# A change to a kernel

A Trainium2 kernel in raw Bass. Each change is traced through the code before it is run; then its result is given, and at the end why.

## The inputs

From the reference program:

~~~python
kernel_name = 'mk_seq_postln_d1_jaxref_r4_667b9b'
~~~

The reference program's inputs, by name, type and shape:

~~~text
L0_attn_hidden_states: float32 [4, 2048, 256]
L0_attn_Wq: float32 [256, 256]
L0_attn_Wk: float32 [256, 256]
L0_attn_Wv: float32 [256, 256]
L0_attn_Wb: float32 [4, 256]
L0_attn_conv_q: float32 [256, 4]
L0_attn_conv_k: float32 [256, 4]
L0_attn_conv_v: float32 [256, 4]
L0_attn_fir_s: float32 [4, 64, 3]
L0_attn_fir_m: float32 [4, 64, 15]
L0_attn_fir_l: float32 [4, 64, 63]
L0_attn_gate_w: float32 [4, 5, 256]
L0_attn_gate_b: float32 [4, 5]
L0_attn_log_temp: float32 [4, 1]
L0_attn_eps_param: float32 [4, 1]
L0_attn_norm_w: float32 [64]
L0_attn_Wo: float32 [256, 256]
L0_ffn_w1_w: float32 [1024, 256]
L0_ffn_w1_s: float32 [1024]
L0_ffn_w2_w: float32 [1024, 256]
L0_ffn_w2_s: float32 [1024]
L0_ffn_h1_w: float32 [1024, 1024]
L0_ffn_h1_s: float32 [1024]
L0_ffn_h2_w: float32 [1024, 1024]
L0_ffn_h2_s: float32 [1024]
L0_ffn_w3_w: float32 [256, 1024]
L0_ffn_w3_s: float32 [256]
~~~

## The kernel

This version passes the check below. Parts that the changes do not touch are left out, as marked.

~~~python
import concourse.bass as bass
from concourse import mybir
from contextlib import ExitStack
f32 = mybir.dt.float32
f32r = mybir.dt.float32r
i32 = mybir.dt.int32
ALU = mybir.AluOpType
ACT = mybir.ActivationFunctionType
AX = mybir.AxisListType
P = 128
BATCH, SEQ, D, HEADS = 4, 2048, 256, 4
DK = D // HEADS
KT = D // P
STEPS = SEQ // P
TOK = BATCH * P
CONV = 4
HALO = CONV - 1
XW = P + HALO
FIRS = (3, 15, 63)
NF = len(FIRS)
WIN = 64
FIRPAD = 3 * WIN
FCH = 8
CH = 32
NQ = P // CH
BH = BATCH * KT
NS = 2 * BH
GRP = STEPS * NS
SLOTS = GRP * NQ // P
# ... lines 30 to 39 stand in the diff
    def __init__(self, nc, sems):
        self.nc, self.ctx, self.sems = nc, ExitStack(), sems
    def sb(self, name, shape, dt=f32):
        return self.ctx.enter_context(self.nc.sbuf_tensor(name, shape, dt))
    def ps(self, name, shape):
        return self.ctx.enter_context(self.nc.psum_tensor(name, shape, f32))
    def sem(self, name):
        return self.sems.enter_context(self.nc.semaphore(name))
    def pair(self, name):
        return [self.sem(f"{name}{i}") for i in range(2)]
# ... lines 50 to 53 left out
    return bass.AP(tensor=ap.tensor, offset=ap.offset, ap=[*ap.ap, [0, n]])
def bcast_mid(ap, n):
    return bass.AP(tensor=ap.tensor, offset=ap.offset, ap=[ap.ap[0], [0, n], *ap.ap[1:]])
def project(nc, sems, io, keep):
    st = Stage(nc, sems)
    with st.ctx:
        w_qkv = st.sb("w_qkv", [P, KT, 3 * D])
        w_gate = st.sb("w_gate", [P, KT, NGATE + HEADS])
        taps = st.sb("taps", [P, 3 * KT, CONV])
        zero = st.sb("zero", [WIN, BATCH, D])
# ... lines 64 to 70 stand in the diff
        vrev = [st.sb(f"vrev{i}", [P, BATCH, D]) for i in range(2)]
# ... lines 72 to 79 stand in the diff
        zeroed = st.sem("p1_zeroed")
        zero_stored = st.sem("p1_zero_stored")
        xt_ready = st.pair("p1_xt_ready")
        proj_ready, tap_done = st.sem("p1_proj_ready"), st.sem("p1_tap_done")
        conv_step, conv_done, silu_done = st.sem("p1_conv_step"), st.sem("p1_conv_done"), st.sem("p1_silu_done")
        sq_done = st.sem("p1_sq_done")
        diag_ready, ktok_ready, vtok_ready, small_ready = (st.sem(f"p1_{n}_ready") for n in ("diag", "ktok", "vtok", "small"))
        diag_out, ktok_out, vtok_out, small_out = (st.sem(f"p1_{n}_out") for n in ("diag", "ktok", "vtok", "small"))
        qk_stored, k_stored, v_stored, r_stored = (st.pair(f"p1_{n}_stored") for n in ("qk", "k", "v", "r"))
        rev_done, vrev_ready, vrev_out = st.sem("p1_rev_done"), st.sem("p1_vrev_ready"), st.sem("p1_vrev_out")
        NL = 4
        CB = 3 * KT
        with nc.Block() as block:
            @block.sync
            def _(sp):
                sp.dma_start(const[:, :], io["const"]).then_inc(loaded, 16)
                sp.dma_start(w_qkv[:, :, :], io["w_qkv"]).then_inc(loaded, 16)
                sp.dma_start(w_gate[:, :, :], io["w_gate"]).then_inc(loaded, 16)
# ... lines 98 to 110 stand in the diff
                    sp.dma_start(io["vr_s"][:, bass.ds(t * -P + (SEQ - P), P), :].rearrange("b p d -> p b d"),
                                 vrev[p][:, :, :]).then_inc(r_stored[p], 16)
                load(0, 0)
                load(1, 1)
                sp.wait_ge(zeroed, 1)
# ... lines 116 to 126 stand in the diff
                    sp.wait_ge(v_stored[p], 8 * STEPS + 16)
                    sp.wait_ge(r_stored[p], 8 * STEPS + 16)
                sp.wait_ge(zero_stored, 16)
# ... lines 130 to 205 stand in the diff
                def silu(t, p, cb):
                    act.wait_ge(conv_done, t * CB + cb + 3)
                    nc.scalar.activation(yT[p][:, cb, :].rearrange("p (b n) -> p b n", b=BATCH),
                                         acc[cb % 3][:, :, :], ACT.Silu).then_inc(silu_done, 1)
# ... lines 210 to 306 stand in the diff
        prm = st.sb("prm", [P, NGATE + 2 * HEADS])
        itemp = st.sb("itemp", [P, HEADS])
        eps = st.sb("eps", [P, HEADS])
        slope = st.sb("slope", [P, HEADS])
        half = st.sb("half", [P, STEPS * BATCH, HEADS])
        lg = st.sb("lg", [P, STEPS * BATCH, HEADS, 5])
        mx = st.sb("mx", [P, STEPS * BATCH * HEADS])
        beta = st.sb("beta", [P, STEPS * BATCH, HEADS])
        ssk = st.sb("ssk", [P, STEPS * BATCH, HEADS])
        gam = st.sb("gam", [P, STEPS, 2, BH])
# ... lines 317 to 323 stand in the diff
        lgf = lg[:, :, :, :].rearrange("p t h f -> p (t h) f")
        blocks = gdiag[:, :, :].rearrange("p t (s j) -> p (t s) j", j=CH)
        def streams(ap):
            return ap.rearrange("p (t b) (k r) -> p t r (b k)", t=STEPS, r=2)
        prm_in, exps, roots = st.sem("p2_prm_in"), st.sem("p2_exps"), st.sem("p2_roots")
# ... lines 329 to 335 stand in the diff
                src = io["prm"]
                sp.dma_start(prm[:, :], bass.AP(tensor=src.tensor, offset=0, ap=[[0, P], [1, NGATE + 2 * HEADS]])).then_inc(prm_in, 16)
                sp.wait_ge(diag_scaled, 1)
                sp.dma_start(io["a_s"], blocks).then_inc(diag_stored, 16)
                sp.wait_ge(diag_stored, 16)
                for q in range(NQ):
                    for g in range(GRP // P):
                        sp.dma_start(tri[:, q * (GRP // P) + g, :, :],
                                     io["a_s"][q * CH:q * CH + CH, g * P:g * P + P, :].rearrange("i g j -> g i j")
                                     ).then_inc(tri_in, 16)
                sp.wait_ge(inv_done, GRP // P)
                for name, buf in (("t_s", inv), ("d_s", tri)):
                    if buf is tri:
                        sp.wait_ge(turned, 1)
                    for q in range(NQ):
                        for g in range(GRP // P):
                            sp.dma_start(io[name][q * CH:q * CH + CH, g * P:g * P + P, :].rearrange("j g i -> g j i"),
                                         buf[:, q * (GRP // P) + g, :, :]).then_inc(inv_stored, 16)
                sp.wait_ge(inv_stored, 16 * 2 * SLOTS)
            @block.scalar
            def _(act):
                act.wait_ge(prm_in, 16)
                nc.scalar.activation(itemp[:, :], prm[:, NGATE:NGATE + HEADS], ACT.Exp, scale=-1.0).then_inc(exps, 1)
                nc.scalar.activation(beta[:, :, :], raw[:, :, NGATE:NGATE + HEADS], ACT.Exp, scale=-1.0).then_inc(exps, 1)
                act.wait_ge(to_exp, 1)
                nc.scalar.activation(lgf, lgf, ACT.Exp).then_inc(exps, 1)
                act.wait_ge(to_root, 1)
                nc.scalar.activation(scales[:, 0, :, :].rearrange("p t (b h) -> p (t b) h", b=BATCH), ssk[:, :, :], ACT.Sqrt)
                nc.scalar.activation(rq[:, :, :], rq[:, :, :], ACT.Sqrt).then_inc(roots, 1)
                act.wait_ge(inv_done, GRP // P)
                nc.scalar.activation(tri[:, :, :, :], inv[:, :, :, :].rearrange("p s c i -> p s i c"), ACT.Copy).then_inc(turned, 1)
            @block.vector
            def _(dve):
                n = [0]
                def link(ins):
                    n[0] += 1
                    ins.then_inc(chain, 1)
# ... lines 373 to 379 stand in the diff
                dve.wait_ge(exps, 1)
                link(nc.vector.tensor_tensor(lg[:, :, :, :], lg[:, :, :, :],
                                             bcast(bcast_mid(itemp[:, :], NT), 5), ALU.mult))
                link(nc.vector.tensor_reduce(mx[:, :], lgf, AX.X, ALU.max))
                nc.vector.tensor_tensor(lgf, lgf, bcast(mx[:, :], 5), ALU.subtract).then_inc(to_exp, 1)
                link(nc.vector.tensor_scalar(eps[:, :], prm[:, NGATE + HEADS:NGATE + 2 * HEADS], 0.0, 0.2, ALU.max, ALU.min))
                link(nc.vector.tensor_scalar(slope[:, :], eps[:, :], -5.0, 1.0, ALU.mult, ALU.add))
                dve.wait_ge(exps, 2)
                link(nc.vector.tensor_scalar(beta[:, :, :], beta[:, :, :], 1.0, None, ALU.add))
# ... lines 389 to 401 left out
                nc.vector.tensor_tensor(blocks, blocks, bcast_mid(const[:, C_DIAG:C_DIAG + CH], GRP),
                                        ALU.mult).then_inc(diag_scaled, 1)
# ... lines 404 to 409 left out
                dve.wait_ge(tri_in, 16 * SLOTS)
                for i in range(1, CH):
                    pr = prod[:, 0:SLOTS * i * i].rearrange("p (s c j) -> p s c j", s=SLOTS, c=i)
                    a = tri[:, :, i, 0:i]
                    a = bass.AP(tensor=a.tensor, offset=a.offset, ap=[a.ap[0], a.ap[1], [0, i], a.ap[2]])
                    link(nc.vector.tensor_tensor(pr, inv[:, :, 0:i, 0:i], a, ALU.mult))
                    link(nc.vector.tensor_reduce(inv[:, :, 0:i, i:i + 1].rearrange("p s c o -> p s (c o)"), pr, AX.X, ALU.add))
                dve.wait_ge(gam_turned, 1)
                for g in range(GRP // P):
# ... lines 419 to 424 stand in the diff
                for g in range(GRP // P):
                    last = nc.tensor.transpose(gamT[:, g, :], gam[:, :, :, :].rearrange("p t r s -> p (t r s)")[:, g * P:g * P + P],
                                               const[:, C_ID:C_ID + P])
                last.then_inc(gam_turned, 1)
def fir(nc, sems, io, keep):
    st = Stage(nc, sems)
    with st.ctx:
        win = [st.sb(f"win{i}", [P, BATCH, 2 * STEPS, DK]) for i in range(2)]
        toe = [st.sb(f"toe{i}", [P, FCH, NF, WIN]) for i in range(2)]
        mixed = [st.sb(f"mixed{i}", [P, STEPS * BATCH, DK]) for i in range(2)]
        part = [[st.sb(f"part{i}{f}", [P, FCH, STEPS * BATCH]) for f in range(NF)] for i in range(2)]
# ... lines 436 to 441 left out
        conv_ready, scaled = st.sem("p3_conv_ready"), st.sem("p3_scaled")
        two_done, mixed_done = st.sem("p3_two_done"), st.sem("p3_mixed_done")
        mixed_stored = st.pair("p3_mixed_stored")
        with nc.Block() as block:
            @block.sync
            def _(sp):
                def windows(h):
                    for b in range(BATCH):
                        src = io["vr_s"]
# ... lines 451 to 453 left out
                def store(h):
                    sp.wait_ge(mixed_done, (h + 1) * NG + 2)
                    for b in range(BATCH):
                        sp.dma_start(io["mix_s"][:, :, b, h * DK:h * DK + DK].rearrange("t p d -> p t d"),
                                     mixed[h % 2][:, b:NT:BATCH, :]).then_inc(mixed_stored[h % 2], 16)
                for h in range(HEADS):
# ... lines 460 to 462 left out
                    for g in range(NG):
# ... lines 464 to 466 left out
                        src = io["firp"]
# ... lines 468 to 473 left out
                for i in range(2):
                    sp.wait_ge(mixed_stored[i], 16 * BATCH * (HEADS // 2 + 1))
            @block.tensor
            def _(pe):
# ... lines 478 to 493 left out
            def _(dve):
                dve.sem_inc(scaled, 2)
                dve.sem_inc(mixed_done, 2)
                for p in range(2):
                    dve.sem_inc(mixed_stored[p], 16 * BATCH)
                with dve.Fori(0, HEADS // 2) as i:
                    for hp in range(2):
                        h = i * 2 + hp
                        for g in range(NG):
# ... lines 503 to 513 left out
                            nc.vector.tensor_tensor(
                                mixed[hp][:, :, g * FCH:g * FCH + FCH].rearrange("p t c -> p c t"),
                                two[g % 2][:, :, :], part[g % 2][2][:, :, :], ALU.add).then_inc(mixed_done, 1)
            @block.gpsimd
            def _(pool):
                with pool.Fori(0, HEADS // 2) as i:
                    for hp in range(2):
                        h = i * 2 + hp
                        for g in range(NG):
                            n = h * NG + g
                            pool.wait_ge(scaled, n + 3)
                            pool.wait_ge(mixed_done, n + 1)
                            nc.gpsimd.tensor_tensor(two[g % 2][:, :, :], part[g % 2][0][:, :, :], part[g % 2][1][:, :, :],
                                                    ALU.add).then_inc(two_done, 1)
def delta(nc, sems, io, keep):
    st = Stage(nc, sems)
    with st.ctx:
# ... lines 531 to 537 left out
        ktok = [st.sb(f"kt{i}", [P, BATCH, D]) for i in range(2)]
# ... lines 539 to 562 left out
        X = [st.ps(f"X{i}", [P, BH // 2, 2, DK]) for i in range(2)]
        Y = [st.ps(f"Y{i}", [P, BH // 2, 2, DK]) for i in range(2)]
        SI = Y[0][:, :, :, :].rearrange("p s r d -> p (s r) d")
        const, scales = keep["const"], keep["scales"]
        ident = const[:, C_ID:C_ID + P]
# ... lines 568 to 575 left out
        power_set, par_in, wo_done, s_zero, d_zero = (st.sem(f"p4_{n}") for n in ("power_set", "par_in", "wo_done", "s_zero", "d_zero"))
        qk_in, kt_in, vt_in, x_in, mix_in, d_in = (st.pair(f"p4_{n}_in") for n in ("qk", "kt", "vt", "x", "mix", "d"))
        round_ready, dve_out, act_out = st.sem("p4_round_ready"), st.sem("p4_dve_out"), st.sem("p4_act_out")
        x_ready, x_done, y_ready, u_done = (st.sem(f"p4_{n}") for n in ("x_ready", "x_done", "y_ready", "u_done"))
        o_ready, s_ready, s_done, o_done = (st.sem(f"p4_{n}") for n in ("o_ready", "s_ready", "s_done", "o_done"))
        v2_done, direct_done, prep_done = st.sem("p4_v2_done"), st.sem("p4_direct_done"), st.sem("p4_prep_done")
        mixed, sq_done, ss_done, rs_done, on_done, st_done, pool_link = (
            st.sem(f"p4_{n}") for n in ("mixed", "sq_done", "ss_done", "rs_done", "on_done", "st_done", "pool_link"))
# ... lines 584 to 594 left out
        with nc.Block() as block:
            @block.sync
            def _(sp):
                sp.dma_start(wo_raw[:, :, :], io["w_o"]).then_inc(par_in, 16)
                sp.dma_start(norm_w[:, :], io["norm_w"]).then_inc(par_in, 16)
                def load(t, p):
                    sp.dma_start(qk[p][:, :, :], row(io["qk_s"], t)).then_inc(qk_in[p], 16)
                    for q in range(NQ):
                        part = slice(q * CH, q * CH + CH)
                        sp.dma_start(ddiag[p][part, :, part], io["d_s"][part, bass.ds(t * NS, NS), :]).then_inc(d_in[p], 16)
                        sp.dma_start(tdiag[p][part, :, part], io["t_s"][part, bass.ds(t * NS, NS), :]).then_inc(d_in[p], 16)
                    sp.dma_start(vtok[p][:, :, :], io["v_s"][:, bass.ds(t * P, P), :].rearrange("b p d -> p b d")).then_inc(vt_in[p], 16)
                    sp.dma_start(ktok[p][:, :, :], row(io["k_s"], t)).then_inc(kt_in[p], 16)
# ... lines 608 to 616 left out
                def store(t, p):
                    sp.wait_ge(x1_done, t + 1)
                    sp.dma_start(row(io["x1_s"], t), y[p][:, :, :]).then_inc(x1_stored[p], 16)
# ... lines 620 to 641 left out
            def _(pe):
# ... lines 643 to 651 left out
                def run(kinds, seq, t, p, n, tp, dve0, act0):
                    for r, (kind, g, _) in enumerate(seq):
# ... lines 654 to 670 left out
                        par, half = g // 2, g % 2
                        if kind in "KNQABC":
                            for j in range(4):
                                s = half * 4 + j
                                b, hh = s // KT, s % KT
                                c = par * BH + s
                                if kind in "KQ":
                                    rows = slice(64 * par, 64 * par + DK)
# ... lines 679 to 694 left out
                def from_state(t, p):
                    pe.wait_ge(s_done, t * 2 + 2)
                    pe.wait_ge(o_done, t * 2 + 2)
                    for s in range(BH):
                        b, hh = s // KT, s % KT
# ... lines 700 to 711 left out
                def outputs(t, p, n):
                    pe.wait_ge(u_done, t * 2 + 2)
                    for s in range(BH):
                        b, hh = s // KT, s % KT
# ... lines 716 to 723 left out
                    for s in range(BH):
                        b, hh = s // KT, s % KT
# ... lines 726 to 732 left out
                def step(t, p, n, nn, seq, dve0, act0, last_c):
                    rest = (seq, t + 1, 1 - p, nn, t - 1, dve0, act0)
                    from_state(t, p)
                    run("K", *rest)
                    run("T", *rest)
                    pe.wait_ge(dve_out, last_c)
                    solve(t, p)
                    run("N", *rest)
                    run("W", *rest)
                    outputs(t, p, n)
                    run("QABC", *rest)
# ... lines 744 to 768 left out
            def arrived(eng, seq, kind, g, round0):
                r = next(i for i, x in enumerate(seq) if x[:2] == (kind, g))
                eng.wait_ge(round_ready, round0 + r + 1)
                return R[r % 4]
# ... lines 773 to 775 left out
            def _(act):
# ... lines 777 to 782 left out
                def step(t, seq, round0, pre, tail):
                    if tail:
                        copy_rounds("T", seq, round0)
                    for i in range(2):
                        act.wait_ge(y_ready, t * 2 + i + 1)
                        nc.scalar.activation(us[:, 4 * i:4 * i + 4, :, :], Y[i][:, :, :, :], ACT.Copy).then_inc(u_done, 1)
                    if pre:
                        copy_rounds("N", seq, round0)
                    act.wait_ge(mixed, t + 1)
                    nc.scalar.activation(osq[:, :, :, :], o[:, :, :, :], ACT.Square).then_inc(sq_done, 1)
# ... lines 793 to 800 left out
            def _(dve):
# ... lines 802 to 825 left out
                def outputs(t, p):
# ... lines 827 to 832 left out
                    for par in range(2):
                        rows = slice(64 * par, 64 * par + DK)
# ... lines 835 to 871 left out
                def step(t, p, ntail, seq, round0, dve0, pre, tail):
# ... lines 873 to 908 left out
            def _(pool):
# ... lines 910 to 953 left out
def round_weights(nc, sems, io, wr, flag, total):
    st = Stage(nc, sems)
    with st.ctx:
        CW = 2048
        NCH = W_END // CW
        raw = [st.sb(f"wraw{i}", [P, CW]) for i in range(2)]
# ... lines 960 to 966 left out
        with nc.Block() as block:
            @block.sync
            def _(sp):
                for c in range(NCH):
                    if c >= 2:
                        sp.wait_ge(diff_done, c - 1)
                    sp.dma_start(raw[c % 2][:, :], io["ffn_w"][:, c * CW:c * CW + CW]).then_inc(raw_in[c % 2], 16)
                sp.wait_ge(flag_done, 1)
                sp.dma_start(io["flag_s"], flag[:, :]).then_inc(flag_stored, 16)
                sp.wait_ge(flag_stored, 16)
            @block.vector
            def _(dve):
                nc.vector.memset(ones[:, :], 1.0)
                for c in range(NCH):
                    dve.wait_ge(raw_in[c % 2], 16 * (c // 2) + 16)
                    nc.vector.tensor_copy(wr[:, c * CW:c * CW + CW], raw[c % 2][:, :]).then_inc(rounded, 1)
                    dve.wait_ge(rounded, c + 1)
                    if c:
                        dve.wait_ge(worst_done, c)
                    nc.vector.tensor_tensor(diff[:, :], raw[c % 2][:, :], wr[:, c * CW:c * CW + CW].bitcast(f32),
                                            ALU.subtract).then_inc(diff_done, 1)
                    dve.wait_ge(diff_done, c + 1)
                    nc.vector.tensor_reduce(worst[:, c:c + 1], diff[:, :], AX.X, ALU.max,
                                            apply_absolute_value=True).then_inc(worst_done, 1)
                dve.wait_ge(worst_done, NCH)
                nc.vector.tensor_reduce(most[:, :], worst[:, :], AX.X, ALU.max).then_inc(most_done, 1)
            @block.tensor
            def _(pe):
                pe.wait_ge(most_done, 1)
                nc.tensor.matmul(total, most[:, :], ones[:, :], start=True, stop=True).then_inc(total_ready, 1)
            @block.scalar
            def _(act):
                act.wait_ge(total_ready, 1)
                nc.scalar.activation(flag[:, :], total, ACT.Copy).then_inc(flag_done, 1)
def ffn(nc, sems, io, keep):
    outer = Stage(nc, sems)
    with outer.ctx:
# ... lines 1004 to 1017 left out
        ident = keep["const"][:, C_ID:C_ID + P]
# ... lines 1019 to 1046 left out
        with nc.Block() as block:
            @block.sync
            def _(sp):
                sp.dma_start(scol[:, :], io["scol"]).then_inc(par_in, 16)
                src = io["srow"]
                sp.dma_start(srow[:, :], bass.AP(tensor=src.tensor, offset=0, ap=[[0, P], [1, D]])).then_inc(par_in, 16)
                def load(t, p):
                    sp.dma_start(x1[p][:, :, :], row(io["x1_s"], t)).then_inc(x_in[p], 16)
                def store(t, p):
                    sp.wait_ge(out_done, t + 1)
                    sp.dma_start(io["out"][:, bass.ds(t * P, P), :].rearrange("b p d -> p b d"), z[p][:, :, :]).then_inc(out_stored[p], 16)
# ... lines 1058 to 1090 left out
            def _(pe):
                def turn(p, n):
                    pe.wait_ge(x_in[p], n * 16 + 16)
                    for k in range(KT):
                        for b in range(BATCH):
                            last = nc.tensor.transpose(T[:, k, b * P:b * P + P], x1[p][:, b, k * P:k * P + P], ident)
                    last.then_inc(tr_ready, 1)
# ... lines 1098 to 1173 left out
            def _(act):
# ... lines 1175 to 1211 left out
            def _(dve):
                dve.wait_ge(par_in, 32)
                dve.sem_inc(f_ready, F0)
                dve.sem_inc(o_free, 1)
                dve.sem_inc(blk_used, 2)
                for p in range(2):
                    dve.sem_inc(out_stored[p], 16)
# ... lines 1219 to 1228 left out
                def layers(t, general, after_first):
                    for m in range(HT):
# ... lines 1231 to 1235 left out
                        nc.vector.scalar_tensor_tensor(out=dst, in0=B[(2 * m + 1) % 4][:, :], scalar=scol[:, HT + m:HT + m + 1],
                                                       in1=gate[m % 2][:, :], op0=ALU.mult, op1=ALU.mult).then_inc(f_ready, 1)
# ... lines 1238 to 1249 left out
                def tail(t, p, n):
                    def scale():
                        dve.wait_ge(o_ready, t + 1)
                        dve.wait_ge(out_stored[p], n * 16 + 16)
                        nc.vector.tensor_tensor(z[p][:, :, :], O[:, :, :], bcast_mid(srow[:, :], BATCH), ALU.mult).then_inc(o_free, 1)
                    def residual():
                        dve.wait_ge(o_free, t + 2)
                        nc.vector.tensor_tensor(z[p][:, :, :], z[p][:, :, :], x1[p][:, :, :], ALU.add).then_inc(z_done, 1)
# ... lines 1258 to 1292 left out
            def _(pool):
                nc.gpsimd.memset(ln_eps[:, :], LN_EPS)
                nc.gpsimd.memset(power[:, :], -0.5).then_inc(power_set, 1)
                pool.wait_ge(power_set, 1)
                def tail(t):
                    pool.wait_ge(var_done, t + 1)
                    nc.gpsimd.tensor_tensor(rstd[:, :], mv[:, :, 1:2].rearrange("p b o -> p (b o)"), ln_eps[:, :],
                                            ALU.add).then_inc(rs_link, 1)
                    pool.wait_ge(rs_link, t + 1)
                    nc.gpsimd.tensor_tensor(rstd[:, :], rstd[:, :], power[:, :], ALU.pow).then_inc(rstd_done, 1)
                def emit(general):
                    with pool.Fori(0, STEPS) as t:
                        tail(t)
                either(pool, emit)
# ... lines 1307 to 1312 left out
                "const": whole.sb("const", [P, C_END]),
# ... lines 1314 to 1318 left out
                keep["raw"] = early.sb("raw", [P, STEPS * BATCH, NRAW])
                keep["gdiag"] = early.sb("gdiag", [P, 2 * STEPS, BH * CH])
# ... lines 1321 to 1325 left out
def host_layout(np, a):
# ... lines 1327 to 1329 left out
    xt = np.stack([cols[:, :, t * P:t * P + XW] for t in range(STEPS)])
    xt = xt.reshape(STEPS, BATCH, KT, P, XW).transpose(0, 3, 2, 1, 4)
# ... lines 1332 to 1335 left out
    w_qkv = np.concatenate([kmajor(g[n]) for n in ("Wq", "Wk", "Wv")], axis=2)
    w_gate = np.concatenate([kmajor(g["gate_w"].reshape(NGATE, D)), kmajor(g["Wb"])], axis=2)
    taps = np.concatenate([g[n].reshape(KT, P, CONV) for n in ("conv_q", "conv_k", "conv_v")]).transpose(1, 0, 2)
    firp = np.zeros((D, NF, FIRPAD), np.float32)
    for f, (n, k) in enumerate(zip(("fir_s", "fir_m", "fir_l"), FIRS)):
        firp[:, f, WIN - 1:WIN - 1 + k] = g[n].reshape(D, k)[:, ::-1]
    prm = np.concatenate([g["gate_b"].reshape(-1), g["log_temp"].reshape(-1), g["eps_param"].reshape(-1)])[None]
    ffn_w = np.concatenate([kmajor(g[n]).reshape(P, -1) for n in ("w1_w", "w2_w", "h1_w", "h2_w", "w3_w")], axis=1)
    scol = np.concatenate([columns(g[n]) for n in ("w1_s", "w2_s", "h1_s", "h2_s")], axis=1)
    i, j = np.arange(P)[:, None], np.arange(P)[None, :]
    const = np.zeros((P, C_END), np.float32)
    const[:, C_ID:C_ID + P] = i == j
# ... lines 1348 to 1353 stand in the diff
            "norm_w": np.concatenate([g["norm_w"]] * 2)[:, None]}
SCRATCH = {
    "qk_s": (STEPS, P, 2 * KT, TOK),
    "k_s": (STEPS, P, BATCH, D),
    "v_s": (BATCH, SEQ, D),
    "vr_s": (BATCH, SEQ + WIN, D),
    "a_s": (P, GRP, CH),
    "d_s": (P, GRP, CH),
    "t_s": (P, GRP, CH),
# ... lines 1363 to 1366 left out
def kernel(**inputs):
# ... lines 1368 to 1372 left out
    io = {k[3:]: nc.dram_tensor(k, v.shape, f32, kind="ExternalInput").ap() for k, v in arrays.items()}
    for k, shape in SCRATCH.items():
        io[k] = nc.dram_tensor(k, shape, f32).ap()
    io["out"] = nc.dram_tensor("out", (BATCH, SEQ, D), f32, kind="ExternalOutput").ap()
# ... lines 1377 to 1379 left out
~~~

## The check

Each version is built for the chip and then run in the instruction-level simulator with its race detector on. The run must end, and the outputs must be finite and agree with the reference within bounds. A version can fail by a data race, a semaphore race, a deadlock, NaN or inf, wrong values, a read of memory that it has not written, or a refusal by the build. The simulator fills memory that was never written with NaN and refuses most reads of bytes that still belong to an earlier tile. The race detector takes semaphore waits and drains, with what follows from them, as order. Queue order serves between TensorE's matmuls and transposes, except in the row-tile case below; on another engine it does not order a compute instruction's write after an earlier compute instruction's read, whatever the distance. It also counts as data races, when nothing orders them, two engines on one PSUM bank and 32-partition quadrant, reads included; two matmuls from different row tiles of one tiling mode into one bank and quadrant; and two Pool instructions in which different Q7 cores both read or both write the same 16 partitions, the cores being counted from each operand's start partition. A wait on an engine's compute instruction covers its earlier compute instructions. Most reads of SBUF or PSUM bytes last written under another tensor's name are refused, padding included.

## Change 1, to the kernel above

~~~diff
--- before.py
+++ after.py
@@ -30,10 +30,10 @@
 HID = 1024
 HT = HID // P
 NGATE = HEADS * 5
-NRAW = NGATE + HEADS + 2 * HEADS
+NRAW = NGATE + HEADS + HEADS
 LN_EPS = 1e-5
 L2_EPS = 1e-6
-C_ID, C_OFF, C_ATT, C_DIAG, C_SEL, C_END = 0, P, 2 * P, 3 * P, 3 * P + CH, 3 * P + CH + 2
+C_ID, C_OFF, C_ATT, C_DIAG, C_ONE, C_SEL, C_END = 0, P, 2 * P, 3 * P, 3 * P + CH, 3 * P + 2 * CH, 3 * P + 2 * CH + 2
 W1, W2, H1, H2, W3 = 0, KT * HID, 2 * KT * HID, 2 * KT * HID + HT * HID, 2 * KT * HID + 2 * HT * HID
 W_END = W3 + HT * D
 class Stage:
@@ -64,7 +64,7 @@
         xt = [st.sb(f"xt{i}", [P, KT, BATCH, XW]) for i in range(2)]
         acc = [st.sb(f"acc{i}", [P, BATCH, P]) for i in range(3)]
         yT = [st.sb(f"yT{i}", [P, 3 * KT, TOK]) for i in range(2)]
-        sq = st.sb("sq", [P, 2 * KT, TOK])
+        sq = st.sb("sq", [P, KT, TOK])
         ktok = [st.sb(f"ktok{i}", [P, BATCH, D]) for i in range(2)]
         vtok = [st.sb(f"vtok{i}", [P, BATCH, D]) for i in range(2)]
         yrev = [st.sb(f"yrev{i}", [P, KT, BATCH, P]) for i in range(2)]
@@ -72,8 +72,8 @@
         proj = [st.ps(f"proj{i}", [P, BATCH, 2 * P]) for i in range(2)]
         side = [st.ps(f"side{i}", [P, 512]) for i in range(2)]
         tok = st.ps("tok", [P, BATCH, D])
-        gates = side[0][:, 256:256 + BATCH * 24].rearrange("p (b n) -> p b n", b=BATCH)
-        norms = side[1][:, 256:256 + BATCH * 8].rearrange("p (b n) -> p b n", b=BATCH)
+        gates = side[0][:, 0:BATCH * 24].rearrange("p (b n) -> p b n", b=BATCH)
+        norms = side[1][:, 0:BATCH * HEADS].rearrange("p (b n) -> p b n", b=BATCH)
         const, raw, gdiag = keep["const"], keep["raw"], keep["gdiag"]
         ident, headsel = const[:, C_ID:C_ID + P], const[:, C_SEL:C_SEL + 2]
         loaded = st.sem("p1_loaded")
@@ -98,13 +98,16 @@
                 sp.dma_start(taps[:, :, :], io["taps"]).then_inc(loaded, 16)
                 def load(t, p):
                     sp.dma_start(xt[p][:, :, :, :], row(io["xt"], t)).then_inc(xt_ready[p], 16)
-                def store(t, p):
+                def store(t, p, more):
                     n = t + 1
                     sp.wait_ge(silu_done, n * CB - KT)
                     sp.dma_start(row(io["qk_s"], t), yT[p][:, 0:2 * KT, :]).then_inc(qk_stored[p], 16)
+                    if more:
+                        sp.wait_ge(small_ready, n)
+                        load(t + 2, p)
                     sp.wait_ge(ktok_out, n)
                     sp.dma_start(row(io["k_s"], t), ktok[p][:, :, :]).then_inc(k_stored[p], 16)
-                    sp.wait_ge(vtok_out, n + 1)
+                    sp.wait_ge(vtok_out, n)
                     sp.dma_start(io["v_s"][:, bass.ds(t * P, P), :].rearrange("b p d -> p b d"),
                                  vtok[p][:, :, :]).then_inc(v_stored[p], 16)
                     sp.wait_ge(vrev_out, n + 1)
@@ -116,11 +119,9 @@
                 sp.dma_start(io["vr_s"][:, SEQ:SEQ + WIN, :].rearrange("b p d -> p b d"), zero[:, :, :]).then_inc(zero_stored, 16)
                 with sp.Fori(0, STEPS // 2 - 1) as i:
                     for p in range(2):
-                        store(i * 2 + p, p)
-                        sp.wait_ge(small_ready, i * 2 + p + 1)
-                        load(i * 2 + p + 2, p)
+                        store(i * 2 + p, p, True)
                 for p in range(2):
-                    store(STEPS - 2 + p, p)
+                    store(STEPS - 2 + p, p, False)
                 for p in range(2):
                     sp.wait_ge(qk_stored[p], 8 * STEPS)
                     sp.wait_ge(k_stored[p], 8 * STEPS + 16)
@@ -130,76 +131,68 @@
             @block.tensor
             def _(pe):
                 pe.wait_ge(loaded, 16 * NL)
-                def products(t, p):
-                    for cb in range(CB):
-                        pe.wait_ge(conv_done, t * CB + cb + 1)
-                        for half in range(2):
-                            for k in range(KT):
-                                last = nc.tensor.matmul(
-                                    proj[cb % 2][:, 2 * half:2 * half + 2, 0:XW], w_qkv[:, k, cb * P:cb * P + P],
-                                    xt[p][:, k, 2 * half:2 * half + 2, :], start=(k == 0), stop=(k == KT - 1))
-                        last.then_inc(proj_ready, 1)
-                def after(t, p):
+                def products(t, p, cb):
+                    pe.wait_ge(conv_done, t * CB + cb + 1)
+                    for half in range(2):
+                        for k in range(KT):
+                            last = nc.tensor.matmul(
+                                proj[cb % 2][:, 2 * half:2 * half + 2, 0:XW], w_qkv[:, k, cb * P:cb * P + P],
+                                xt[p][:, k, 2 * half:2 * half + 2, :], start=(k == 0), stop=(k == KT - 1))
+                    last.then_inc(proj_ready, 1)
+                def turn(src):
+                    for b in range(BATCH):
+                        for hh in range(KT):
+                            last = nc.tensor.transpose(tok[:, b, hh * P:hh * P + P], src(hh, b), ident)
+                    return last
+                def keys(t, p):
                     pe.wait_ge(silu_done, t * CB + 2 * KT)
                     pe.wait_ge(vrev_out, t + 1)
-                    pe.wait_ge(diag_out, t + 1)
                     pe.wait_ge(small_out, t + 1)
-                    for b in range(BATCH):
-                        for hh in range(KT):
-                            last = nc.tensor.transpose(tok[:, b, hh * P:hh * P + P],
-                                                       yT[p][:, KT + hh, b * P:b * P + P], ident)
-                    last.then_inc(ktok_ready, 1)
+                    turn(lambda hh, b: yT[p][:, KT + hh, b * P:b * P + P]).then_inc(ktok_ready, 1)
                     for b in range(BATCH):
                         for hh in range(KT):
                             for par in range(2):
                                 kk = yT[p][64 * par:64 * par + DK, KT + hh, :]
-                                c = (b * KT + hh) * CH
-                                for q in range(NQ):
-                                    part = kk[:, b * P + q * CH:b * P + q * CH + CH]
-                                    last = nc.tensor.matmul(side[par][q * CH:q * CH + CH, c:c + CH], part, part,
+                                c = (b * KT + hh) * 2 * CH
+                                for q in range(0, NQ, 2):
+                                    part = kk[:, b * P + q * CH:b * P + (q + 2) * CH]
+                                    last = nc.tensor.matmul(side[par][q * CH:(q + 2) * CH, c:c + 2 * CH], part, part,
                                                             start=True, stop=True)
                     last.then_inc(diag_ready, 1)
-                    pe.wait_ge(diag_out, t + 2)
+                def small(t, p):
+                    pe.wait_ge(diag_out, t + 1)
                     for b in range(BATCH):
                         for k in range(KT):
                             nc.tensor.matmul(gates[:, b, :], xt[p][:, k, b, HALO:XW], w_gate[:, k, :],
                                              start=(k == 0), stop=(k == KT - 1))
                     pe.wait_ge(sq_done, t + 1)
-                    for j in range(2):
-                        for hh in range(KT):
-                            for b in range(BATCH):
-                                c = j * HEADS + 2 * hh
-                                last = nc.tensor.matmul(norms[:, b, c:c + 2], sq[:, j * KT + hh, b * P:b * P + P],
-                                                        headsel, start=True, stop=True)
+                    for hh in range(KT):
+                        for b in range(BATCH):
+                            last = nc.tensor.matmul(norms[:, b, 2 * hh:2 * hh + 2], sq[:, hh, b * P:b * P + P],
+                                                    headsel, start=True, stop=True)
                     last.then_inc(small_ready, 1)
+                def values(t, p):
                     pe.wait_ge(silu_done, t * CB + CB)
                     pe.wait_ge(ktok_out, t + 1)
-                    for b in range(BATCH):
-                        for hh in range(KT):
-                            last = nc.tensor.transpose(tok[:, b, hh * P:hh * P + P],
-                                                       yT[p][:, 2 * KT + hh, b * P:b * P + P], ident)
-                    last.then_inc(vtok_ready, 1)
+                    turn(lambda hh, b: yT[p][:, 2 * KT + hh, b * P:b * P + P]).then_inc(vtok_ready, 1)
+                def back_to_front(t, p):
                     pe.wait_ge(rev_done, t * KT + KT)
-                    pe.wait_ge(vtok_out, t + 2)
-                    for b in range(BATCH):
-                        for hh in range(KT):
-                            last = nc.tensor.transpose(tok[:, b, hh * P:hh * P + P], yrev[p][:, hh, b, :], ident)
-                    last.then_inc(vrev_ready, 1)
-                def arrived(p, n):
+                    pe.wait_ge(vtok_out, t + 1)
+                    turn(lambda hh, b: yrev[p][:, hh, b, :]).then_inc(vrev_ready, 1)
+                after = {0: keys, 1: small, 2: values, 4: back_to_front}
+                def step(t, p, n, follow):
                     pe.wait_ge(xt_ready[p], n * 16 + 16)
-                arrived(0, 0)
-                products(0, 0)
-                arrived(1, 0)
-                products(1, 1)
-                after(0, 0)
-                with pe.Fori(1, STEPS // 2) as i:
-                    arrived(0, i)
-                    products(i * 2, 0)
-                    after(i * 2 - 1, 1)
-                    arrived(1, i)
-                    products(i * 2 + 1, 1)
-                    after(i * 2, 0)
-                after(STEPS - 1, 1)
+                    for cb in range(CB):
+                        products(t, p, cb)
+                        if follow and cb in after:
+                            after[cb](t - 1, 1 - p)
+                step(0, 0, 0, False)
+                with pe.Fori(0, STEPS // 2 - 1) as i:
+                    step(i * 2 + 1, 1, i, True)
+                    step(i * 2 + 2, 0, i + 1, True)
+                step(STEPS - 1, 1, STEPS // 2 - 1, True)
+                for piece in after.values():
+                    piece(STEPS - 1, 1)
             @block.scalar
             def _(act):
                 act.wait_ge(loaded, 16 * NL)
@@ -210,97 +203,104 @@
                     if cb >= 2 * KT:
                         nc.scalar.activation(yrev[p][:, cb - 2 * KT, :, :][:, :, ::-1], acc[cb % 3][:, :, :],
                                              ACT.Silu).then_inc(rev_done, 1)
-                def tile(t, p):
+                def keys_out(t, p, n):
+                    act.wait_ge(ktok_ready, t + 1)
+                    act.wait_ge(k_stored[p], n * 16 + 16)
+                    nc.scalar.activation(ktok[p][:, :, :], tok[:, :, :], ACT.Copy).then_inc(ktok_out, 1)
+                    act.wait_ge(diag_ready, t + 1)
+                    for par in range(2):
+                        for q in range(NQ):
+                            rows = slice(q * CH, q * CH + CH)
+                            src = side[par][rows, :].rearrange("p (s e c) -> p e s c", e=2, c=CH)[:, q % 2, :, :]
+                            last = nc.scalar.activation(
+                                gdiag[rows, bass.ds(t * 2 + par, 1), :].rearrange("p o (s c) -> p (o s) c", c=CH), src, ACT.Copy)
+                    last.then_inc(diag_out, 1)
+                def reversed_out(t, p, n):
+                    act.wait_ge(vrev_ready, t + 1)
+                    act.wait_ge(r_stored[p], n * 16 + 16)
+                    nc.scalar.activation(vrev[p][:, :, :], tok[:, :, :], ACT.Copy).then_inc(vrev_out, 1)
+                def step(t, p, n, follow, fresh):
                     for cb in range(CB):
                         act.wait_ge(proj_ready, t * CB + cb + 1)
                         if cb >= 3:
                             act.wait_ge(silu_done, t * CB + cb - 2)
                         nc.scalar.activation(acc[cb % 3][:, :, :], proj[cb % 2][:, :, HALO:XW], ACT.Copy,
                                              scale=taps[:, cb, HALO:CONV]).then_inc(tap_done, 1)
+                        if follow and cb == 0:
+                            keys_out(t - 1, 1 - p, n)
                         if cb >= 1:
+                            if cb == 1 and not fresh:
+                                act.wait_ge(qk_stored[p], (n + p) * 16)
+                                act.wait_ge(sq_done, t - 1)
                             silu(t, p, cb - 1)
+                        if follow and cb == 4:
+                            reversed_out(t - 1, 1 - p, n)
                     silu(t, p, CB - 1)
                     act.wait_ge(silu_done, t * CB + CB)
                     act.wait_ge(rev_done, t * KT + KT)
-                def copies(t, p):
-                    for par in range(2):
-                        act.wait_ge(diag_ready, t + 1)
-                        last = nc.scalar.activation(gdiag[:, bass.ds(t * 2 + par, 1), :], side[par][:, 0:BH * CH].rearrange("p (o n) -> p o n", o=1), ACT.Copy)
-                    last.then_inc(diag_out, 1)
-                    act.wait_ge(ktok_ready, t + 1)
-                    nc.scalar.activation(ktok[p][:, :, :], tok[:, :, :], ACT.Copy).then_inc(ktok_out, 1)
-                    act.wait_ge(vrev_ready, t + 1)
-                    nc.scalar.activation(vrev[p][:, :, :], tok[:, :, :], ACT.Copy).then_inc(vrev_out, 1)
-                act.sem_inc(diag_out, 1)
                 act.sem_inc(vrev_out, 1)
                 for p in range(2):
                     act.sem_inc(k_stored[p], 16)
                     act.sem_inc(r_stored[p], 16)
-                tile(0, 0)
-                tile(1, 1)
-                copies(0, 0)
+                step(0, 0, 0, False, True)
+                step(1, 1, 0, True, True)
                 with act.Fori(1, STEPS // 2) as i:
-                    for p in range(2):
-                        t = i * 2 + p
-                        act.wait_ge(qk_stored[p], i * 16)
-                        act.wait_ge(vrev_ready, t - 1)
-                        act.wait_ge(sq_done, t - 1)
-                        tile(t, p)
-                        act.wait_ge(k_stored[1 - p], (i + p) * 16)
-                        act.wait_ge(r_stored[1 - p], (i + p) * 16)
-                        copies(t - 1, 1 - p)
-                act.wait_ge(k_stored[1], 8 * STEPS)
-                act.wait_ge(r_stored[1], 8 * STEPS)
-                copies(STEPS - 1, 1)
+                    step(i * 2, 0, i - 1, True, False)
+                    step(i * 2 + 1, 1, i, True, False)
+                keys_out(STEPS - 1, 1, STEPS // 2 - 1)
+                reversed_out(STEPS - 1, 1, STEPS // 2 - 1)
             @block.vector
             def _(dve):
                 dve.wait_ge(loaded, 16 * NL)
                 dve.sem_inc(conv_done, 2)
-                dve.sem_inc(vtok_out, 1)
                 dve.sem_inc(small_out, 1)
                 for p in range(2):
                     dve.sem_inc(v_stored[p], 16)
-                def tile(t):
-                    for cb in range(CB):
-                        dve.wait_ge(tap_done, t * CB + cb + 1)
-                        for j in range(HALO):
-                            if j:
-                                dve.wait_ge(conv_step, (t * CB + cb) * (HALO - 1) + j)
-                            nc.vector.scalar_tensor_tensor(
-                                out=acc[cb % 3][:, :, :], in0=proj[cb % 2][:, :, j:j + P], scalar=taps[:, cb, j:j + 1],
-                                in1=acc[cb % 3][:, :, :], op0=ALU.mult, op1=ALU.add,
-                            ).then_inc(conv_step if j < HALO - 1 else conv_done, 1)
-                def copies(t, p):
+                def convolution(t, cb):
+                    dve.wait_ge(tap_done, t * CB + cb + 1)
+                    for j in range(HALO):
+                        if j:
+                            dve.wait_ge(conv_step, (t * CB + cb) * (HALO - 1) + j)
+                        nc.vector.scalar_tensor_tensor(
+                            out=acc[cb % 3][:, :, :], in0=proj[cb % 2][:, :, j:j + P], scalar=taps[:, cb, j:j + 1],
+                            in1=acc[cb % 3][:, :, :], op0=ALU.mult, op1=ALU.add,
+                        ).then_inc(conv_step if j < HALO - 1 else conv_done, 1)
+                def small_copies(t):
                     dve.wait_ge(small_ready, t + 1)
                     nc.vector.tensor_copy(raw[:, bass.ds(t * BATCH, BATCH), 0:24], gates[:, :, :])
-                    nc.vector.tensor_copy(raw[:, bass.ds(t * BATCH, BATCH), 24:32], norms[:, :, :]).then_inc(small_out, 1)
+                    nc.vector.tensor_copy(raw[:, bass.ds(t * BATCH, BATCH), 24:24 + HEADS], norms[:, :, :]).then_inc(small_out, 1)
+                def values_out(t, p, n):
                     dve.wait_ge(vtok_ready, t + 1)
+                    dve.wait_ge(v_stored[p], n * 16 + 16)
                     nc.vector.tensor_copy(vtok[p][:, :, :], tok[:, :, :]).then_inc(vtok_out, 1)
-                tile(0)
-                tile(1)
-                copies(0, 0)
-                with dve.Fori(1, STEPS // 2) as i:
-                    for p in range(2):
-                        t = i * 2 + p
-                        tile(t)
-                        dve.wait_ge(v_stored[1 - p], (i + p) * 16)
-                        copies(t - 1, 1 - p)
-                dve.wait_ge(v_stored[1], 8 * STEPS)
-                copies(STEPS - 1, 1)
+                def step(t, p, n, follow):
+                    for cb in range(CB):
+                        convolution(t, cb)
+                        if follow and cb == 1:
+                            small_copies(t - 1)
+                        if follow and cb == 2:
+                            values_out(t - 1, 1 - p, n)
+                step(0, 0, 0, False)
+                with dve.Fori(0, STEPS // 2 - 1) as i:
+                    step(i * 2 + 1, 1, i, True)
+                    step(i * 2 + 2, 0, i, True)
+                step(STEPS - 1, 1, STEPS // 2 - 1, True)
+                small_copies(STEPS - 1)
+                values_out(STEPS - 1, 1, STEPS // 2 - 1)
             @block.gpsimd
             def _(pool):
                 nc.gpsimd.memset(zero[:, :, :], 0.0).then_inc(zeroed, 1)
-                def squares(t, p):
-                    pool.wait_ge(silu_done, t * CB + 2 * KT)
-                    if p or not isinstance(t, int):
+                def squares(t, p, first):
+                    pool.wait_ge(silu_done, t * CB + KT)
+                    if not first:
                         pool.wait_ge(small_ready, t)
-                    nc.gpsimd.tensor_tensor(sq[:, :, :], yT[p][:, 0:2 * KT, :], yT[p][:, 0:2 * KT, :],
+                    nc.gpsimd.tensor_tensor(sq[:, :, :], yT[p][:, 0:KT, :], yT[p][:, 0:KT, :],
                                             ALU.mult).then_inc(sq_done, 1)
-                squares(0, 0)
-                squares(1, 1)
+                squares(0, 0, True)
+                squares(1, 1, False)
                 with pool.Fori(1, STEPS // 2) as i:
                     for p in range(2):
-                        squares(i * 2 + p, p)
+                        squares(i * 2 + p, p, False)
 def weights(nc, sems, io, keep):
     st = Stage(nc, sems)
     with st.ctx:
@@ -317,7 +317,8 @@
         rq = st.sb("rq", [P, STEPS * BATCH, HEADS])
         tri = st.sb("tri", [P, SLOTS, CH, CH])
         inv = st.sb("inv", [P, SLOTS, CH, CH])
-        prod = st.sb("prod", [P, SLOTS * (CH - 1) * (CH - 1)])
+        prod = st.sb("prod", [P, GRP * CH])
+        kk = st.sb("kk", [P, STEPS, 2, BH])
         gamT = st.ps("gamT", [P, GRP // P, P])
         const, raw, gdiag, pw, scales = keep["const"], keep["raw"], keep["gdiag"], keep["pw"], keep["scales"]
         NT = STEPS * BATCH
@@ -329,7 +330,7 @@
         chain, to_exp, to_root = st.sem("p2_chain"), st.sem("p2_to_exp"), st.sem("p2_to_root")
         diag_scaled, diag_stored, tri_in = st.sem("p2_diag_scaled"), st.sem("p2_diag_stored"), st.sem("p2_tri_in")
         inv_done, inv_stored = st.sem("p2_inv_done"), st.sem("p2_inv_stored")
-        gam_turned, turned = st.sem("p2_gam_turned"), st.sem("p2_turned")
+        gam_turned, turned, diag_picked = st.sem("p2_gam_turned"), st.sem("p2_turned"), st.sem("p2_diag_picked")
         with nc.Block() as block:
             @block.sync
             def _(sp):
@@ -373,7 +374,12 @@
                     dve.wait_ge(chain, n[0])
                 nc.vector.memset(inv[:, :, :, :], 0.0)
                 nc.vector.tensor_scalar(rq[:, :, :], raw[:, :, 24:24 + HEADS], L2_EPS, None, ALU.add)
-                nc.vector.tensor_scalar(ssk[:, :, :], raw[:, :, 28:28 + HEADS], L2_EPS, None, ALU.add).then_inc(to_root, 1)
+                dve.wait_ge(diag_picked, 1)
+                link(nc.vector.tensor_reduce(kk[:, :, :, :].rearrange("p t r s -> p (t r s)"),
+                                             prod[:, :].rearrange("p (g j) -> p g j", j=CH), AX.X, ALU.add))
+                for par in range(2):
+                    last = nc.vector.tensor_scalar(streams(ssk[:, :, :])[:, :, par, :], kk[:, :, par, :], L2_EPS, None, ALU.add)
+                last.then_inc(to_root, 1)
                 dve.wait_ge(prm_in, 16)
                 link(nc.vector.tensor_tensor(lg[:, :, :, :].rearrange("p t h f -> p t (h f)"), raw[:, :, 0:NGATE],
                                              bcast_mid(prm[:, 0:NGATE], NT), ALU.add))
@@ -419,6 +425,10 @@
                     part = inv[:, g:SLOTS:GRP // P, :, :]
                     nc.vector.tensor_tensor(part, part, bcast(gamT[:, g, :].rearrange("p (q c) -> p q c", q=NQ), CH),
                                             ALU.mult).then_inc(inv_done, 1)
+            @block.gpsimd
+            def _(pool):
+                nc.gpsimd.tensor_tensor(prod[:, :].rearrange("p (g j) -> p g j", j=CH), blocks,
+                                        bcast_mid(const[:, C_ONE:C_ONE + CH], GRP), ALU.mult).then_inc(diag_picked, 1)
             @block.tensor
             def _(pe):
                 pe.wait_ge(diag_scaled, 1)
@@ -1348,6 +1358,7 @@
     const[:, C_OFF:C_OFF + P] = j // CH > i // CH
     const[:, C_ATT:C_ATT + P] = j >= i
     const[:, C_DIAG:C_DIAG + CH] = np.where(np.arange(CH)[None, :] < i % CH, -1.0, 0.0)
+    const[:, C_ONE:C_ONE + CH] = np.arange(CH)[None, :] == i % CH
     const[:, C_SEL:C_SEL + 2] = i // DK == np.arange(2)[None, :]
     return {"x": x, "xt": xt, "w_qkv": w_qkv, "w_gate": w_gate, "taps": taps, "firp": firp, "prm": prm, "ffn_w": ffn_w,
             "scol": scol, "srow": g["w3_s"][None], "const": const, "w_o": kmajor(g["Wo"]),
~~~

### Trace

1. The hunks, in order.
 - Constants: NRAW goes from 32 to 28. C_ONE is added to `const` (450 columns).
 - `sq` shrinks to KT planes. `gates` and `norms` move to column 0 of `side[0]` and `side[1]`.
 - SP: the load moves into `store`, and the vtok wait becomes `n`.
 - PE: `after` is split into keys, small, values and back_to_front, interleaved with the products. Gram blocks become 64x64.
 - ACT: `keys_out` and `reversed_out` are interleaved, with the waits on `qk_stored` and `sq_done` moved.
 - DVE: copies are interleaved.
 - Pool: squares cover q only.
 - `weights`: key norms come from the Gram diagonal through `prod`, `kk` and `diag_picked`.

2. Constants and space. BH=8, NS=16, GRP=256, SLOTS=8. The old `prod` had 8·31·31=7688 floats; the new one has 256·32=8192, so the largest `prod[:, 0:SLOTS*i*i]` still fits. `kk` adds 1 KiB and `raw` gives back 1 KiB, so growth is small.

3. Gram shape. Column `c = (b*KT+hh)*2*CH` reaches 7·64+64=512, exactly one bank. Outputs cover partitions 0-63 and 64-127. Do two row tiles share a bank? par 0 goes to `side[0]` and par 1 to `side[1]`, so they do not. ACT reads rows q with `[:, q % 2, :, :]`, the diagonal 32-block of each pair, giving [32, 8, 32] on both sides. The values match the old layout.

4. Reuse of `side`. `gates` now overlaps Gram columns. PE `small(t)` waits `diag_out >= t+1`, and that increment sits on the last of eight ACT copies, so it covers all of them. The next `keys` waits `small_out >= t+1`, with an initial 1, meaning DVE finished tile t-1. The removed `diag_out` wait in `keys` is replaced by the one PE already made in `small(t-1)`.

5. Reuse of `tok`. keys waits `vrev_out >= t+1` (initial 1), values waits `ktok_out >= t+1`, and back_to_front waits `vtok_out >= t+1`. The initial `vtok_out` increment is gone, and all its waits dropped by one, SP's included. Each handover is closed.

6. Interleaving for t=1. PE runs cb0, keys(0), cb1, small(0), cb2, values(0), cb3, cb4, back_to_front(0), cb5. ACT runs tap 0, keys_out(0), tap 1, and so on, with reversed_out(0) after cb4. DVE runs small_copies after cb1 and values_out after cb2. Does any engine wait on a later piece? products(cb2) needs conv cb0, and small(0) needs ACT's keys_out, which follows tap 0 only. No cycle appears here.

7. SP `store(0,0,True)` waits `silu_done >= 4`, issues the qk DMA, waits `small_ready >= 1`, then issues load(2,0). The readers of `xt[0]`, products(0) and small(0), are PE work at or before `small_ready`. That load is safe.

8. Store indices held in n. ACT calls `step(i * 2, 0, i - 1, ...)` and `step(i * 2 + 1, 1, i, ...)`. Here n is the per-parity index of tile t-1. For keys_out, `k_stored[p] >= n*16+16` with an initial 16 is correct: tile 1 has n=0 and tile 2 has n=1.

9. The same n is used for tile t itself: `act.wait_ge(qk_stored[p], (n + p) * 16)`. Tile t overwrites `yT[p]`, last used by tile t-2. The removed wait was `qk_stored[p], i * 16`.
 - p=0: n=i-1, so the wait is (i-1)·16 where i·16 is needed.
 - p=1: n=i, so the wait is (i+1)·16 where i·16 is needed.
 Does `qk_stored` have an initial value that shifts this? In `project`, the printed sem_incs give 16 only to `k_stored`, `r_stored` and `v_stored`. SP's final wait of 8·STEPS=128 equals eight stores of 16. There is none.

10. First trip, i=1, t=2, p=0: the wait is `qk_stored[0] >= 0`, met at once. ACT then runs silu(2,0,0), which writes `yT[0][:, 0, :]`. The store of tile 0 reads `yT[0][:, 0:2 * KT, :]` by DMA. Does another chain order them?
 - `sq_done >= 1` covers Pool's read only.
 - proj_ready leads back to `xt_ready[0] >= 32`, the completion of load(2,0), which SP issued after issuing the qk store but not after its completion. The Trainium skill's DMA page says that DMAs on one queue or engine are not ordered by it, and that the completion semaphore is the ordering an author has.
 - keys_out(1) waits `k_stored[1] >= 16`, which the initial increment meets.
 - SP waits on `qk_stored` only at its end.
 So the DMA read and the ACT write have no order: a write after a read with nothing between, independent of how long the DMA takes.

11. Next half, t=3, p=1, n=1: ACT waits `qk_stored[1] >= 32`. store(1) gives 16. store(3) needs `silu_done >= 4*6-2 = 22`, while ACT stands before silu(3,1,0) with `silu_done` at 18. ACT waits for a store that waits for ACT, so this hangs, if the run gets that far.

12. Other `yT` and `yrev` readers. ACT waited diag_ready and vrev_ready of tile t-2 during step t-1, covering the PE reads. Reuse of `acc` is covered by the `silu_done` wait at `cb >= 3` and the step-end `silu_done` and `rev_done` waits. `sq` is guarded by `small_ready >= t`.

13. `weights`. Pool writes `prod` from `blocks` and C_ONE, all in SBUF. DVE waits `diag_picked` before reading `prod`, and before scaling `blocks` in place. The order (t, par, s) of `blocks` matches `kk`, and `streams(ssk)` places head 2·k+r. `kk` is read behind a link. `to_root` sits on the later write and covers `rq`. This closes.

14. Weighing. One wrong index breaks both parities: too weak at t=2, too strong at t=3. The unordered overwrite of `yT[0]` under the qk store is met first, in the earlier tile, and a detector that takes only semaphore order should report it whatever the timing. The hang at t=3 is certain too, and would be the outcome if races were reported only after the run. The forecast is a data race, with the deadlock close behind.

Verdict before the run: it fails with a data race (chance of passing: 2 in 100).

### Result

The version deadlocked.

~~~text
DeadlockException: Deadlock detected!
simulate(): machine quiescent with 22 timeline(s) still parked — deadlock:
  Core 0: ACT waits for SP, SP waits for DVE, DVE waits for ACT.
  The program has branches, so an instruction said to be still to come may never run.
  Core 0: ACT is stuck at I-1001 (EventSemaphore, just before kernel.py:201): p1_qk_stored1 (Sem120) is 16 and must be >= 32. SP I-120 (DMACopy, kernel.py:104) adds 16 on each pass of its loop, and SP is stuck in that loop at I-10502; 1 more instruction would add to it.
  Core 0: SP is stuck at I-10502 (FusedRegOps, just before kernel.py:111): p1_vtok_out (Sem117) is 2 and must be >= 3. DVE I-1184 (TensorCopy, kernel.py:275) adds 1 on each pass of its loop, and DVE is stuck in that loop at I-1167; 3 more instructions would add to it.
  Core 0: DVE is stuck at I-1167 (TensorScalarPtr, kernel.py:264): p1_tap_done (Sem106) is 20 and must be >= 21. ACT I-793 (Activation, kernel.py:227) adds 1 on each pass of 
~~~

## Trying a fix

Steps 9 and 11 found this fault. `p1_qk_stored1` at 16 against 32 is ACT's `(n + p) * 16` at tile 3; `p1_tap_done` 20 against 21 and `p1_vtok_out` 2 against 3 close the ring. Both parities need `i * 16`, which is `(n + 1 - p) * 16`.

~~~diff
--- before.py
+++ after.py
@@ -231,5 +231,5 @@
                         if cb >= 1:
                             if cb == 1 and not fresh:
-                                act.wait_ge(qk_stored[p], (n + p) * 16)
+                                act.wait_ge(qk_stored[p], (n + 1 - p) * 16)
                                 act.wait_ge(sq_done, t - 1)
                             silu(t, p, cb - 1)
~~~

Both calls now wait for exactly the store of tile t-2: `n` is i-1 at parity 0 and i at parity 1. SP can issue that store before ACT reaches tile t, so the ring opens, and the overwrite of `yT[0]` is ordered too. No space or count changes. The remaining risk is a fault in the later stages that this hang hid, such as the Pool product or the diagonal norms in `weights`; both recount cleanly. Chance of passing: 88 in 100.

The patched version passed the check.

The run confirms that `(n + 1 - p) * 16` opens the ring and that the hang hid no later fault that the check finds; the patched version was not run on a chip. The patch cures the fault and keeps the interleaving. At each even tile from tile 2 on, it holds ACT's write into `yT[0]` until the store of two tiles before is complete, as the original wait did. The forecast's "No space or count changes" holds for increments only: the awaited counts change. Passing `i` as a further argument from the two `step` calls in ACT's loop, for this wait alone, would serve equally; `n` has to stay for `keys_out` and `reversed_out`.

## Why change 1 failed

A wait must be reachable by increments that do not stand behind it, and a buffer that a DMA reads may be overwritten only where that read is ordered before the write, which a wait for the DMA's full completion count ensures. Before the change, `i * 16` in ACT's loop over `i` and `p` counted exactly the earlier stores of that parity. The cycle is in the semaphore values alone, so a chip would hang too (not run).

The trace in hindsight. Step 11 found the cycle, and its counts hold. The message adds that SP does not reach `store(3)`: it stops in `store(2)`, on `vtok_out`.

Step 14 went wrong in its forecast. The overwrite does come in the earlier tile, but the step took it that the detector would report it ahead of the hang, which nothing printed supports. The deadlock was certain from the printed waits.

The same index also lets the wait at t=2 pass at once, as step 10 says. But step 10 went too far with "have no order". Within one queue of one DMA engine, a later packet's write comes after an earlier packet's read. load(2,0) is issued after the store on the same queue, and PE waits for its completion before the products that ACT's write needs. If both DMAs spread over the same engines, the read is over by then; across engines nothing orders them. The run went past that overwrite and the message reports no race; whether the detector weighs it as one is not shown. The patched version asks for 16 there, as the original `i * 16` did.

To carry over. When a loop index is re-based during an interleaving, recompute every wait built on it for both parities and check that its increments can come before the wait. Between a possible race and a certain cycle, do not assume which one the check reports first.
